# A change to a kernel

A Trainium2 kernel in raw Bass. Each change is traced through the code before it is run; then its result is given, and at the end why.

## The inputs

From the reference program:

~~~python
kernel_name = 'mk_flamingo_gated_d1_seqx_r8_f94d82'
~~~

The reference program's inputs, by name, type and shape:

~~~text
x: float32 [64, 128, 128]
ctx_1024: float32 [64, 77, 128]
g_xattn: float32 [1]
g_ffn: float32 [1]
L0_xattn_Wk: float32 [128, 128]
L0_xattn_Wq: float32 [128, 128]
L0_xattn_Wv: float32 [128, 128]
L0_ffn_sim_matrix: float32 [128, 16]
L0_ffn_gates: float32 [16]
L0_ffn_q_proj: float32 [16, 128, 128]
L0_ffn_k_proj: float32 [16, 128, 128]
L0_ffn_v_proj: float32 [16, 128, 128]
L0_ffn_o_proj: float32 [16, 128, 128]
~~~

## The kernel

This version passes the check below. Parts that the changes do not touch are left out, as marked.

~~~python
from contextlib import ExitStack
import concourse.bass as bass
from concourse import mybir
ALU = mybir.AluOpType
ACT = mybir.ActivationFunctionType
F32 = mybir.dt.float32
F16 = mybir.dt.float16
U32 = mybir.dt.uint32
I32 = mybir.dt.int32
AX_X = mybir.AxisListType.X
P = 128
G = 4
Q, K, V, O = range(4)
EPS = 1e-5
X_UP = 4096.0
W_UP = 16384.0
W_SLOTS = 4
F_SLOTS = 4
Z_SLOTS = 8
LEAD = 4
O_READY = 7
O_FIRST = 11
GATE_STEPS = 12
EXP_AT = 8
Q_LOW_DVE = (0, 4, 11, 12)
O_LOW_DVE = (1, 6, 9)
def flamingo_gated_moe_attention(nc, x, ctx_in, g_xattn, g_ffn, Wk, Wq, Wv, sim_matrix, gates,
                                 q_proj, k_proj, v_proj, o_proj, out):
    B, T, C = x.shape
    _, S, _ = ctx_in.shape
    E = sim_matrix.shape[1]
    assert T == P and C == P and E == 16 and B % G == 0
    NG = B // G
    N = G * P
    LOOP = (3, NG - 3)
    X_LOADS = [0, G, 2 * G, B // 4, B // 2, 3 * B // 4, B]
    RSQRT_C = float(P) ** -0.5
    PAIRS = E // 2
    with ExitStack() as ctx:
        def sb(name, shape, dt=F32):
            return ctx.enter_context(nc.sbuf_tensor(name, shape, dt))
        def psum(name):
            return ctx.enter_context(nc.psum_tensor(name, [P, N], F32))
        def sem(name):
            return ctx.enter_context(nc.semaphore(name))
# ... lines 46 to 57 left out
        ident = sb("ident", [P, P])
        ones = sb("ones", [P, P])
# ... lines 60 to 63 left out
        gx = sb("gx", [P, 1])
        gf = sb("gf", [P, 1])
        tanh_x = sb("tanh_x", [P, 1])
        tanh_f = sb("tanh_f", [P, 1])
        exp_0 = sb("exp_0", [P, 1])
        gates_b = sb("gates_b", [P, E])
        sig = sb("sig", [P, E])
        sim_sb = sb("sim_sb", [P, E])
        sim_sq = sb("sim_sq", [P, E])
        sim_nrm = sb("sim_nrm", [P, E])
        sn = sb("sn", [P, E])
        wk_sb = sb("wk_sb", [P, P])
        wq_sb = sb("wq_sb", [P, P])
        wv_sb = sb("wv_sb", [P, P])
        m_kq = sb("m_kq", [P, P])
        wvT = sb("wvT", [P, P])
        wmax = sb("wmax", [P, 4])
        wmax_t = sb("wmax_t", [4, 1])
        wmax_d = sb("wmax_d", [4, 4])
        wmax_all = sb("wmax_all", [P, 4])
        w_pow = sb("w_pow", [P, 4])
        w_up = sb("w_up", [P, 4])
        score_scale = sb("score_scale", [P, 1])
        out_scale = sb("out_scale", [P, 1])
# ... lines 88 to 94 left out
        kxT = sb("kxT", [P, G * S])
# ... lines 96 to 122 left out
        w_rows = nc.dram_tensor("w_rows", [NG, E * G, P], F32, kind="Internal").ap()
# ... lines 124 to 134 left out
        acc = [psum("acc_q"), psum("acc_k"), psum("acc_v"), psum("acc_o")]
# ... lines 136 to 138 left out
        m1 = psum("m1")
# ... lines 140 to 142 left out
        small_in = sem("small_in")
# ... lines 144 to 146 left out
        consts = sem("consts")
        passed = sem("passed")
        tanh_done = sem("tanh_done")
        m_kq_done = sem("m_kq_done")
        wvT_done = sem("wvT_done")
        prep_pe = sem("prep_pe")
        prep_dve = sem("prep_dve")
        prep_chain = sem("prep_chain")
        wmax_done = sem("wmax_done")
        wmax_ps = sem("wmax_ps")
        hi_done = sem("hi_done")
        lo_done = sem("lo_done")
        nrm_root = sem("nrm_root")
        bn1_done = sem("bn1_done")
        rstd1_step = sem("rstd1_step")
        xn_done = sem("xn_done")
        xnT_ps = sem("xnT_ps")
# ... lines 164 to 166 left out
        kxT_ps = sem("kxT_ps")
        kxT_sb = sem("kxT_sb")
        xscore_ps = sem("xscore_ps")
# ... lines 170 to 223 left out
        def wait(eng, s, count):
            if not isinstance(count, int) or count > 0:
                eng.wait_ge(s, count)
        def plain(eng):
            eng.sem_inc(passed, 1)
        def cap(groups):
            return min(groups, NG) if isinstance(groups, int) else groups
        def has(g):
            return not isinstance(g, int) or 0 <= g < NG
        def passes(eng, body, loads=()):
            for i in range(-2, LOOP[0]):
                body(i)
            for load in loads:
                eng.wait_ge(load, 16)
            with eng.Fori(LOOP[0], LOOP[1]) as i:
                body(i)
            for i in range(LOOP[1], NG + 2):
                body(i)
        def zq_at(i, s):
            g, e = (i, s + LEAD) if s < E - LEAD else (i + 1, s - E + LEAD)
            return [(g, e)] if has(g) else []
        def zo_at(i, s):
            g, e = (i - 1, s - O_READY - 1) if s > O_READY else (i - 2, s + E - O_READY - 1)
            return [(g, e)] if has(g) else []
        def out_at(i, s):
            g, e = (i - 1, s - O_FIRST) if s >= O_FIRST else (i - 2, s + E - O_FIRST)
            return [(g, e)] if has(g) else []
        def wait_low(eng, g, e, on_dve, pool_sem, dve_sem):
            if e in on_dve:
                wait(eng, dve_sem, len(on_dve) * g + on_dve.index(e) + 1)
            else:
                n = E - len(on_dve)
                wait(eng, pool_sem, n * g + e - sum(d < e for d in on_dve) + 1)
        def wait_zq_low(eng, g, e):
            wait_low(eng, g, e, Q_LOW_DVE, zq_lo_pool, zq_lo_dve)
        def wait_zo_low(eng, g, e):
            wait_low(eng, g, e, O_LOW_DVE, zo_lo_pool, zo_lo_dve)
        def wait_used(eng, g, e, used, last):
            if e == E - 1:
                wait(eng, last, g + 1)
            else:
                wait(eng, used, (E - 1) * g + e + 1)
        def before(g, e, slots):
            return (g, e - slots) if e >= slots else (g - 1, E + e - slots)
        def rows(t, g, b):
            return t[:, bass.ds(G * g + b, 1), :].rearrange("p a c -> p (a c)")
        def tok(b):
            return slice(b * P, (b + 1) * P)
        HIGH_AT = [(-1, 2), (-1, 4), (-1, 8), (0, 1)]
        LOW_AT = [(-1, 7), (-1, 9), (-1, 10), (0, 3)]
        @block.sync
        def _(sp):
            x_v = x.rearrange("b n c -> n b c")
            c_v = ctx_in.rearrange("b s c -> s b c")
            o_v = out.rearrange("b n c -> n b c")
            def load_x(c):
                seqs = slice(X_LOADS[c], X_LOADS[c + 1])
                sp.dma_start(x_all[:, seqs, :], x_v[:, seqs, :]).then_inc(x_in[c], 16)
# ... lines 282 to 284 left out
            sp.dma_start(wk_sb[:], Wk).then_inc(kq_in, 16)
            for m, w in enumerate((q_proj, k_proj, v_proj, o_proj)):
                sp.dma_start(stage[:, m], w.rearrange("e c h -> c e h")).then_inc(proj_in[m], 16)
                if m == 0:
                    load_x(1)
            for c in range(2, len(X_LOADS) - 1):
                load_x(c)
            def load_context(g):
                sp.wait_ge(ctxT_ps, g)
                sp.dma_start(ctx_g[:], c_v[:, bass.ds(G * g, G), :]).then_inc(ctx_loaded, 16)
            def weight_rows(g):
                wait(sp, wT_sb, g + 1)
                sp.dma_start(w_rows[bass.ds(g, 1)].rearrange("a r n -> (a r) n"), wT[:]).then_inc(w_rows_in, 16)
                wait(sp, w_rows_in, 16 * g + 16)
                plain(sp)
            def spread(g, j, ring, done, full_done):
                wait(sp, full_done, E * g + 2 * (j - W_SLOTS + 1))
                src = w_rows[bass.ds(g, 1), 2 * G * j:2 * G * (j + 1), :].rearrange("a r n -> (a r n)")
                sp.dma_start(ring[:, j % W_SLOTS].rearrange("p e n -> p (e n)"),
                             src.partition_broadcast(P)).then_inc(done[j % W_SLOTS], 16)
            def spread_q(g, j):
                if has(g):
                    spread(g, j, wq_bc, wq_in, zq_full_done)
            def spread_o(g, j):
                if has(g):
                    if isinstance(g, int) and g == 0 and j == 0:
                        sp.wait_ge(lo_done, 4)
                    spread(g, j, wo_bc, wo_in, zo_full_done)
            def store(g):
                wait(sp, out_done, g + 1)
                sp.dma_start(o_v[:, bass.ds(G * g, G), :], x_all[:, bass.ds(G * g, G), :]).then_inc(out_stored, 16)
            def body(i):
                g1, g2, gc, gd = i + 2, i + 1, i - 1, i - 2
                for s in range(E):
                    if s % 2 == 1:
                        spread_o(gc, s // 2)
                    if s in (2, 4):
                        spread_q(i, PAIRS - 2 + s // 4)
                    if s == 7 and has(g1 + 1):
                        load_context(g1 + 1)
                    if s == 9 and has(g2):
                        weight_rows(g2)
                        for j in range(3):
                            spread_q(g2, j)
                    if s == 12:
                        spread_q(g2, 3)
                    if s == 13 and has(gd):
                        store(gd)
                    if s == 14:
                        spread_q(g2, 4)
                    if s == 15:
                        spread_q(g2, 5)
# ... lines 337 to 339 left out
        def _(pool):
            nc.gpsimd.memset(ident[:], 0.0).then_inc(pool_set, 1)
            nc.gpsimd.memset(ones[:], 1.0)
            nc.gpsimd.memset(w_new[:], 0.0)
            nc.gpsimd.memset(minus_half[:], -0.5)
            nc.gpsimd.memset(plus_half[:], 0.5)
            nc.gpsimd.iota(iota_i[:], pattern=[[1, E]], base=0, channel_multiplier=0).then_inc(pool_set, 1)
            pool.wait_ge(pool_set, 2)
            nc.gpsimd.affine_select(out=ident[:], in_=ident[:], compare_op=ALU.not_equal, fill=1.0, base=0,
                                    pattern=[[-1, P]], channel_multiplier=1).then_inc(consts, 1)
            def setup_norms():
                pool.wait_ge(prep_dve, 3)
                nc.gpsimd.tensor_tensor(sim_nrm[:], sim_sq[:], plus_half[:], ALU.pow).then_inc(nrm_root, 1)
            def first_rstd(g):
                wait(pool, bn1_done, 2 * g + 2)
                plain(pool)
                wait(pool, xn_done, g)
                plain(pool)
                nc.gpsimd.tensor_scalar(shift1[:], mv1[:, :, 0], -1.0, None, ALU.mult)
                nc.gpsimd.tensor_scalar(rstd1[:], mv1[:, :, 1], EPS, None, ALU.add).then_inc(rstd1_step, 1)
                wait(pool, rstd1_step, 3 * g + 1)
                nc.gpsimd.tensor_tensor(rstd1[:], rstd1[:], minus_half[:], ALU.pow).then_inc(rstd1_step, 1)
                wait(pool, rstd1_step, 3 * g + 2)
                nc.gpsimd.tensor_tensor(shift1[:], shift1[:], rstd1[:], ALU.mult).then_inc(rstd1_step, 1)
            def second_rstd(g):
                wait(pool, bn2_done, 2 * g + 2)
                plain(pool)
                wait(pool, x2_done, g)
                plain(pool)
                nc.gpsimd.tensor_scalar(shift2[:], mv2[:, :, 0], -1.0, None, ALU.mult)
                nc.gpsimd.tensor_scalar(rstd2[:], mv2[:, :, 1], EPS, None, ALU.add).then_inc(rstd2_step, 1)
                wait(pool, rstd2_step, 3 * g + 1)
                nc.gpsimd.tensor_tensor(rstd2[:], rstd2[:], minus_half[:], ALU.pow).then_inc(rstd2_step, 1)
                wait(pool, rstd2_step, 3 * g + 2)
                nc.gpsimd.tensor_tensor(shift2[:], shift2[:], rstd2[:], ALU.mult).then_inc(rstd2_step, 1)
            def second_norm(g):
                wait(pool, rnorm_done, g)
                plain(pool)
                nc.gpsimd.tensor_scalar(norm2[:], mv2[:, :, 1], float(C), None, ALU.mult).then_inc(norm_step, 1)
                wait(pool, norm_step, 3 * g + 1)
                nc.gpsimd.tensor_tensor(norm2[:], norm2[:], plus_half[:, 0:G], ALU.pow).then_inc(norm_step, 1)
                wait(pool, norm_step, 3 * g + 2)
                nc.gpsimd.tensor_tensor(norm2[:], norm2[:], rstd2[:], ALU.mult).then_inc(norm_step, 1)
            def zq_low(g, e):
                wait(pool, zq_hi_done, E * g + e + 1)
                nc.gpsimd.tensor_tensor(zq[:, 1, e % Z_SLOTS, :], zq_full[:, e % F_SLOTS, :],
                                        zq[:, 0, e % Z_SLOTS, :], ALU.subtract).then_inc(zq_lo_pool, 1)
            def zo_low(g, e):
                wait(pool, zo_hi_done, E * g + e + 1)
                nc.gpsimd.tensor_tensor(zo[:, 1, e % Z_SLOTS, :], zo_full[:, e % F_SLOTS, :],
                                        zo[:, 0, e % Z_SLOTS, :], ALU.subtract).then_inc(zo_lo_pool, 1)
            def body(i):
                g1, g2 = i + 2, i + 1
                if isinstance(i, int) and i == -2:
                    first_rstd(0)
                    setup_norms()
                for s in range(E):
                    if s == 0 and has(g2):
                        second_rstd(g2)
                    for g, e in zq_at(i, s):
                        if e not in Q_LOW_DVE:
                            zq_low(g, e)
                    for g, e in zo_at(i, s):
                        if e not in O_LOW_DVE:
                            zo_low(g, e)
                    if s == 1 and has(g2):
                        second_norm(g2)
                    if s == 11 and has(g1 + 1):
                        first_rstd(g1 + 1)
            passes(pool, body)
        @block.scalar
        def _(act):
            act.dma_start(gx[:], g_xattn.partition_broadcast(P)).then_inc(small_in, 16)
            act.dma_start(gf[:], g_ffn.partition_broadcast(P)).then_inc(small_in, 16)
            act.dma_start(gates_b[:], gates.partition_broadcast(P)).then_inc(small_in, 16)
            act.dma_start(wv_sb[:], Wv).then_inc(small_in, 16)
            act.dma_start(sim_sb[:], sim_matrix).then_inc(small_in, 16)
            act.wait_ge(small_in, 16 * 5)
            nc.scalar.activation(sig[:], gates_b[:], ACT.Sigmoid)
            nc.scalar.activation(tanh_x[:], gx[:], ACT.Tanh)
            nc.scalar.activation(tanh_f[:], gf[:], ACT.Tanh).then_inc(tanh_done, 1)
            act.wait_ge(tanh_done, 1)
            nc.scalar.activation(exp_0[:], tanh_f[:], ACT.Exp)
            act.wait_ge(prep_pe, 2)
            nc.scalar.activation(m_kq[:], acc[Q][:, 0:P], ACT.Copy).then_inc(m_kq_done, 1)
            nc.scalar.activation(wvT[:], acc[K][:, 0:P], ACT.Copy, scale=tanh_x[:]).then_inc(wvT_done, 1)
            def weight_high(m):
                act.wait_ge(prep_dve, 5)
                nc.scalar.activation(w_hi[:, m], stage[:, m], ACT.Copy, scale=w_up[:, m:m + 1]).then_inc(hi_done, 1)
            def zq_high(g, e):
                wait(act, zq_full_done, E * g + e + 1)
                wait_used(act, *before(g, e, Z_SLOTS), zq_used, acc_ps[V])
                nc.scalar.activation(zq[:, 0, e % Z_SLOTS, :], zq_full[:, e % F_SLOTS, :],
                                     ACT.Copy).then_inc(zq_hi_done, 1)
            def zo_high(g, e):
                if isinstance(g, int) and g == 0 and e == 0:
                    act.wait_ge(lo_done, 4)
                wait(act, zo_full_done, E * g + e + 1)
                wait_used(act, *before(g, e, Z_SLOTS), zo_used, acc_ps[O])
                nc.scalar.activation(zo[:, 0, e % Z_SLOTS, :], zo_full[:, e % F_SLOTS, :],
                                     ACT.Copy).then_inc(zo_hi_done, 1)
            def body(i):
                g1, g2, gc, gd = i + 2, i + 1, i - 1, i - 2
                for s in range(E):
                    if s == E - 1 and has(i):
                        wait(act, cscore_ps, i)
                        wait(act, v_tok_ps, i)
                        for m, dst in enumerate((qT, kT, vT)):
                            wait(act, acc_ps[m], i + 1)
                            nc.scalar.activation(dst[:], acc[m][:], ACT.Copy,
                                                 scale=1.0 / (X_UP * W_UP)).then_inc(acc_sb[m], 1)
                    for g, e in zq_at(i, s):
                        zq_high(g, e)
# ... lines 453 to 475 left out
                    if s == 2 and has(g2):
                        wait(act, x2T_ps, g2 + 1)
                        wait(act, x2T_moved, g2)
                        wait(act, logit_ps, g2)
                        nc.scalar.activation(x2T[:], m0[:], ACT.Copy, scale=X_UP).then_inc(x2T_sb, 1)
                    if s == 3 and has(g1):
                        wait(act, rstd1_step, 3 * g1 + 3)
                        wait(act, xnT_ps, g1)
                        for b in range(G):
# ... lines 485 to 487 left out
                    if s == 4 and has(gc):
                        wait(act, cpT_ps, gc + 1)
                        wait(act, oT_ps, gc)
                        nc.scalar.activation(pcT[:], m1[:], ACT.Copy).then_inc(cpT_sb, 1)
                    if s == 5 and has(g1):
                        wait(act, xnT_ps, g1 + 1)
                        wait(act, xscore_ps, g1)
                        nc.scalar.activation(xnT[:], m0[:], ACT.Copy).then_inc(xnT_sb, 1)
                    if s == 5 and has(g2):
                        wait(act, gate_arg_done, g2 + 1)
                        nc.scalar.activation(gate_e[:], gate_arg[:], ACT.Exp).then_inc(gate_exp, 1)
                    if s == 6 and has(g1):
                        wait(act, ctxT_ps, g1 + 1)
                        wait(act, vx_ps, g1)
                        nc.scalar.activation(ctxT[:], m1[:, 0:G * S], ACT.Copy).then_inc(ctxT_sb, 1)
                    if s == 7 and has(g1):
                        wait(act, kxT_ps, g1 + 1)
                        wait(act, xscore_ps, g1)
                        nc.scalar.activation(kxT[:], m1[:, 0:G * S], ACT.Copy, scale=RSQRT_C).then_inc(kxT_sb, 1)
                    if s == 8 and has(g2):
                        wait(act, wT_ps, g2 + 1)
                        wait(act, w_rows_in, 16 * g2)
                        nc.scalar.activation(wT[:], m0[0:E * G, 0:P], ACT.Copy).then_inc(wT_sb, 1)
                    if s == 10 and has(gd):
                        wait(act, acc_ps[O], gd + 1)
                        wait(act, out_tok_ps, gd)
                        nc.scalar.activation(outT[:], acc[O][:], ACT.Copy).then_inc(acc_sb[O], 1)
                    if s == 10 and has(g1):
                        wait(act, xmax_done, g1 + 1)
# ... lines 517 to 527 left out
                    if s == 11 and has(g2):
                        wait(act, x2T_sb, g2 + 1)
                        wait(act, zq_full_done, E * g2)
                        nc.scalar.activation(x2T_p[:], x2T[:], ACT.Copy).then_inc(x2T_moved, 1)
                    if s == 12 and has(g1):
                        wait(act, pxT_ps, g1 + 1)
                        wait(act, att_ps, g1)
                        nc.scalar.activation(pxT[:], m1[0:S, :], ACT.Copy).then_inc(pxT_sb, 1)
                    if isinstance(i, int) and (i, s) in HIGH_AT:
                        weight_high(HIGH_AT.index((i, s)))
            passes(act, body)
        @block.vector
        def _(dve):
            def stats(g, src, bn, mv, done):
                plain(dve)
                for b in range(G):
                    last = nc.vector.bn_stats(bn[:, b, :], rows(src, g, b))
                last.then_inc(done, 1)
                wait(dve, done, 2 * g + 1)
                plain(dve)
                for b in range(G):
                    last = nc.vector.bn_aggr(mv[:, b, :], bn[:, b, :])
                last.then_inc(done, 1)
            def setup():
                dve.wait_ge(small_in, 16 * 5)
                nc.vector.tensor_tensor(sim_sq[:], sim_sb[:], sim_sb[:], ALU.mult).then_inc(prep_dve, 1)
                dve.wait_ge(consts, 1)
                nc.vector.tensor_copy(iota_f[:], iota_i[:]).then_inc(prep_dve, 1)
                dve.wait_ge(prep_pe, 3)
                nc.vector.tensor_copy(sim_sq[:], acc[V][:, 0:E]).then_inc(prep_dve, 1)
            def weight_max(m):
                dve.wait_ge(proj_in[m], 16)
                nc.vector.tensor_reduce(wmax[:, m:m + 1], stage[:, m].rearrange("p e h -> p (e h)"), AX_X,
                                        ALU.max, apply_absolute_value=True).then_inc(wmax_done, 1)
            def setup_weights():
                dve.wait_ge(nrm_root, 1)
                step = prep_chain
                nc.vector.tensor_scalar(sim_nrm[:], sim_nrm[:], 1e-12, None, ALU.max).then_inc(step, 1)
                dve.wait_ge(step, 1)
                nc.vector.reciprocal(sim_nrm[:], sim_nrm[:]).then_inc(step, 1)
                dve.wait_ge(step, 2)
                nc.vector.tensor_tensor(sn[:], sim_sb[:], sim_nrm[:], ALU.mult).then_inc(prep_dve, 1)
                dve.wait_ge(wmax_ps, 1)
                nc.vector.tensor_reduce(wmax_t[:], acc[V][0:4, 0:P], AX_X, ALU.max).then_inc(step, 1)
                dve.wait_ge(step, 3)
                nc.vector.tensor_scalar(wmax_d[:], ident[0:4, 0:4], wmax_t[:], None, ALU.mult).then_inc(step, 1)
                dve.wait_ge(wmax_ps, 2)
                nc.vector.tensor_scalar(wmax_all[:], acc[K][:, 0:4], 2.0 ** -60, 2.0 ** 60, ALU.max,
                                        ALU.min).then_inc(step, 1)
                dve.wait_ge(step, 5)
                nc.vector.tensor_scalar(w_pow[:].bitcast(U32), wmax_all[:].bitcast(U32), 0x7F800000, None,
                                        ALU.bitwise_and).then_inc(step, 1)
                dve.wait_ge(step, 6)
                nc.vector.reciprocal(w_up[:], w_pow[:]).then_inc(step, 1)
                nc.vector.tensor_scalar(score_scale[:], w_pow[:, Q:Q + 1], w_pow[:, K:K + 1], RSQRT_C,
                                        ALU.mult, ALU.mult)
                nc.vector.tensor_scalar(out_scale[:], w_pow[:, V:V + 1], w_pow[:, O:O + 1], 1.0 / W_UP,
                                        ALU.mult, ALU.mult).then_inc(step, 1)
                dve.wait_ge(step, 8)
                nc.vector.tensor_scalar(w_up[:], w_up[:], W_UP, None, ALU.mult).then_inc(prep_dve, 1)
                dve.wait_ge(tanh_done, 1)
                nc.vector.tensor_scalar(out_scale[:], out_scale[:], tanh_f[:], None, ALU.mult).then_inc(prep_dve, 1)
            def weight_low(m):
                dve.wait_ge(hi_done, m + 1)
                nc.vector.scalar_tensor_tensor(
                    out=w_lo[:, m].rearrange("p e h -> p (e h)"), in0=stage[:, m].rearrange("p e h -> p (e h)"),
                    scalar=w_up[:, m:m + 1], in1=w_hi[:, m].rearrange("p e h -> p (e h)"),
                    op0=ALU.mult, op1=ALU.subtract).then_inc(lo_done, 1)
            def gate_logits(g):
                def link(ins, n):
                    ins.then_inc(gate_step, 1)
                    dve.wait_ge(gate_step, GATE_STEPS * g + n)
# ... lines 600 to 612 left out
                def link(ins, n):
                    ins.then_inc(gate_step, 1)
                    dve.wait_ge(gate_step, GATE_STEPS * g + n)
# ... lines 616 to 633 left out
            def gate_softmax(g):
                def link(ins, n):
                    ins.then_inc(gate_step, 1)
                    dve.wait_ge(gate_step, GATE_STEPS * g + n)
                wait(dve, gate_exp, g + 1)
                link(nc.vector.tensor_tensor(mask[:], gate_e[:], mask[:], ALU.mult), EXP_AT + 1)
                link(nc.vector.reduce_sum(wsum[:], mask[:], AX_X), EXP_AT + 2)
                link(nc.vector.reciprocal(wsum[:], wsum[:]), EXP_AT + 3)
                wait(dve, wT_ps, g)
                nc.vector.tensor_tensor(w_new[:, 0].rearrange("p e b -> p b e"), mask[:],
                                        wsum[:].unsqueeze(2).broadcast_to([P, G, E]), ALU.mult).then_inc(w_ready, 1)
                dve.sem_inc(gate_step, 1)
            def zq_scale(g, e):
                if e == 0:
                    wait(dve, x2T_moved, g + 1)
                if e % 2 == 0:
                    j = e // 2
                    wait(dve, wq_in[j % W_SLOTS], 16 * (PAIRS // W_SLOTS * g + j // W_SLOTS + 1))
                wait_zq_low(dve, *before(g, e, F_SLOTS))
                nc.vector.tensor_tensor(zq_full[:, e % F_SLOTS, :], wq_bc[:, e // 2 % W_SLOTS, e % 2], x2T_p[:],
                                        ALU.mult).then_inc(zq_full_done, 1)
            def zo_scale(g, e):
                if e == 0:
                    wait(dve, oT_ps, g + 1)
                if e % 2 == 0:
                    j = e // 2
                    wait(dve, wo_in[j % W_SLOTS], 16 * (PAIRS // W_SLOTS * g + j // W_SLOTS + 1))
                wait_zo_low(dve, *before(g, e, F_SLOTS))
                nc.vector.tensor_tensor(zo_full[:, e % F_SLOTS, :], wo_bc[:, e // 2 % W_SLOTS, e % 2], oT_p[:],
                                        ALU.mult).then_inc(zo_full_done, 1)
            def zq_low(g, e):
                wait(dve, zq_hi_done, E * g + e + 1)
                nc.vector.tensor_tensor(zq[:, 1, e % Z_SLOTS, :], zq_full[:, e % F_SLOTS, :],
                                        zq[:, 0, e % Z_SLOTS, :], ALU.subtract).then_inc(zq_lo_dve, 1)
            def zo_low(g, e):
                wait(dve, zo_hi_done, E * g + e + 1)
                nc.vector.tensor_tensor(zo[:, 1, e % Z_SLOTS, :], zo_full[:, e % F_SLOTS, :],
                                        zo[:, 0, e % Z_SLOTS, :], ALU.subtract).then_inc(zo_lo_dve, 1)
            def first_stats(g):
                if isinstance(g, int):
                    dve.wait_ge(x_in[max(c for c, first in enumerate(X_LOADS) if first <= g * G)], 16)
                wait(dve, rstd1_step, 3 * g)
                stats(g, x_all, bn1, mv1, bn1_done)
            def body(i):
                g1, g2, gc, gd = i + 2, i + 1, i - 1, i - 2
                first, second = isinstance(i, int) and i == -2, isinstance(i, int) and i == -1
                if first:
                    first_stats(0)
                    setup()
                    weight_max(Q)
                for s in range(E):
                    for g, e in zq_at(i, s):
                        zq_scale(g, e)
# ... lines 687 to 711 left out
                    if s == 9 and has(g1):
                        wait(dve, xscore_ps, g1 + 1)
                        wait(dve, xexp_done, g1)
                        nc.vector.tensor_reduce(nmax_x[:], m1[:, 0:G * S].rearrange("p (b t) -> p b t", b=G),
                                                AX_X, ALU.max, negate=True).then_inc(xmax_done, 1)
                    if s == 9 and first:
                        weight_max(K)
                    if s == 10 and has(g1 + 1):
                        first_stats(g1 + 1)
                    if s == 11 and has(g1):
                        wait(dve, xexp_done, g1 + 1)
                        nc.vector.reciprocal(rsum_x[:], sum_x[:]).then_inc(rsum_x_done, 1)
                    if s == 11 and first:
                        weight_max(V)
                    if s == 12 and has(gd):
                        wait(dve, out_tok_ps, gd + 1)
# ... lines 728 to 749 left out
                        wait(dve, norm_step, 3 * g1)
                        stats(g1, x_all, bn2, mv2, bn2_done)
                    if s == 15 and first:
                        weight_max(O)
                        setup_weights()
                    for g, e in zq_at(i, s):
                        if e in Q_LOW_DVE:
                            zq_low(g, e)
                    for g, e in zo_at(i, s):
                        if e in O_LOW_DVE:
                            zo_low(g, e)
                    if isinstance(i, int) and (i, s) in LOW_AT:
                        weight_low(LOW_AT.index((i, s)))
            passes(dve, body, x_in)
        @block.tensor
        def _(pe):
            pe.wait_ge(kq_in, 16 * 2)
            nc.tensor.matmul(acc[Q][:, 0:P], wk_sb[:], wq_sb[:], start=True, stop=True).then_inc(prep_pe, 1)
            pe.wait_ge(consts, 1)
            pe.wait_ge(small_in, 16 * 5)
            nc.tensor.transpose(acc[K][:, 0:P], wv_sb[:], ident[:]).then_inc(prep_pe, 1)
            pe.wait_ge(prep_dve, 1)
            nc.tensor.matmul(acc[V][:, 0:E], ones[:], sim_sq[:], start=True, stop=True).then_inc(prep_pe, 1)
            def share_weight_max():
                pe.wait_ge(wmax_done, 4)
                pe.wait_ge(prep_dve, 3)
                nc.tensor.transpose(acc[V][0:4, 0:P], wmax[:], ident[:]).then_inc(wmax_ps, 1)
                pe.wait_ge(prep_chain, 4)
                pe.wait_ge(wvT_done, 1)
                nc.tensor.matmul(acc[K][:, 0:4], ones[0:4, :], wmax_d[:], start=True, stop=True).then_inc(wmax_ps, 1)
            def experts(i, s):
                if isinstance(i, int) and i == 0 and s == 0:
                    pe.wait_ge(lo_done, 3)
                    pe.wait_ge(wmax_ps, 2)
                    pe.wait_ge(prep_chain, 5)
                wait_zq_low(pe, i, s)
                for m in (Q, K, V):
                    if s == 0:
                        wait(pe, acc_sb[m], i)
                    for n, (w, half) in enumerate(((w_hi, 0), (w_lo, 0), (w_hi, 1))):
                        last = nc.tensor.matmul(acc[m][:], w[:, m, s, :], zq[:, half, s % Z_SLOTS, :],
                                                start=(s == 0 and n == 0), stop=(s == E - 1 and n == 2))
                        if (m, n) in SMALL_AT:
                            small_product(i, s, SMALL_AT.index((m, n)))
                    if s == E - 1:
                        last.then_inc(acc_ps[m], 1)
                if s < E - 1:
                    last.then_inc(zq_used, 1)
            def out_expert(g, e):
                if isinstance(g, int) and g == 0 and e == 0:
                    pe.wait_ge(lo_done, 4)
                wait_zo_low(pe, g, e)
                if e == 0:
                    wait(pe, acc_sb[O], g)
                for n, (w, half) in enumerate(((w_hi, 0), (w_lo, 0), (w_hi, 1))):
                    last = nc.tensor.matmul(acc[O][:], w[:, O, e, :], zo[:, half, e % Z_SLOTS, :],
                                            start=(e == 0 and n == 0), stop=(e == E - 1 and n == 2))
                last.then_inc(acc_ps[O] if e == E - 1 else zo_used, 1)
            SMALL_AT = [(Q, 1), (K, 0), (K, 2), (V, 1)]
            def small_product(i, s, b):
                g1, g2 = i + 2, i + 1
                if s == 4 and has(g2):
                    if b == 0:
                        if isinstance(i, int) and i == -1:
                            pe.wait_ge(prep_dve, 4)
                        wait(pe, x2T_sb, g2 + 1)
                    last = nc.tensor.matmul(m0[:, b * E:(b + 1) * E], x2T[:, tok(b)], sn[:],
                                            start=True, stop=True)
                    if b == G - 1:
                        last.then_inc(logit_ps, 1)
                if s == 9 and has(g1):
                    if b == 0:
                        wait(pe, xnT_sb, g1 + 1)
                        wait(pe, kxT_sb, g1 + 1)
                    last = nc.tensor.matmul(m1[:, b * S:(b + 1) * S], xnT[:, tok(b)],
                                            kxT[:, b * S:(b + 1) * S], start=True, stop=True)
                    if b == G - 1:
                        last.then_inc(xscore_ps, 1)
            def body(i):
                g1, g2, gc, gd = i + 2, i + 1, i - 1, i - 2
                if isinstance(i, int) and i == -1:
                    share_weight_max()
                for s in range(E):
                    if has(i):
                        experts(i, s)
                    else:
                        for b in range(G):
                            small_product(i, s, b)
                    for g, e in out_at(i, s):
# ... lines 839 to 862 left out
                        for b in range(G):
                            last = nc.tensor.transpose(m1[:, tok(b)], pc[:, b, :], ident[:])
                        last.then_inc(cpT_ps, 1)
                    if s == 5 and has(g1):
                        wait(pe, xn_done, g1 + 1)
                        wait(pe, logit_read, cap(i + 2))
                        for b in range(G):
                            last = nc.tensor.transpose(m0[:, tok(b)], xn[:, b, :], ident[:])
                        last.then_inc(xnT_ps, 1)
                    if s == O_READY and has(gc):
                        wait(pe, v_tok_sb, gc + 1)
                        wait(pe, cpT_sb, gc + 1)
                        wait(pe, zo_full_done, E * gc)
# ... lines 876 to 923 left out
                            last = nc.tensor.matmul(m1[:, tok(b)], pxT[:, tok(b)], vx[:, tok(b)],
                                                    start=True, stop=True)
                        last.then_inc(att_ps, 1)
            passes(pe, body)
_INS = ['x', 'ctx_1024', 'g_xattn', 'g_ffn', 'L0_xattn_Wk', 'L0_xattn_Wq', 'L0_xattn_Wv', 'L0_ffn_sim_matrix',
        'L0_ffn_gates', 'L0_ffn_q_proj', 'L0_ffn_k_proj', 'L0_ffn_v_proj', 'L0_ffn_o_proj']
def kernel(**inputs):
# ... lines 931 to 936 left out
    for name in _INS:
        a = _np.ascontiguousarray(inputs[name])
        arrays[f"in_{name}_dram"] = a
        args.append(nc.dram_tensor(f"in_{name}_dram", a.shape, _mybir.dt.from_np(a.dtype), kind="ExternalInput").ap())
    out = nc.dram_tensor("out_dram", arrays["in_x_dram"].shape, _mybir.dt.float32, kind="ExternalOutput").ap()
# ... lines 942 to 945 left out
~~~

## The check

Each version is built for the chip and then run in the instruction-level simulator with its race detector on. The run must end, and the outputs must be finite and agree with the reference within bounds. A version can fail by a data race, a semaphore race, a deadlock, NaN or inf, wrong values, a read of memory that it has not written, or a refusal by the build. The simulator fills memory that was never written with NaN and refuses most reads of bytes that still belong to an earlier tile.

## Change 1, to the kernel above

~~~diff
--- before.py
+++ after.py
@@ -157,6 +157,8 @@
         hi_done = sem("hi_done")
         lo_done = sem("lo_done")
         nrm_root = sem("nrm_root")
+        nrm_step = sem("nrm_step")
+        out_prep = sem("out_prep")
         bn1_done = sem("bn1_done")
         rstd1_step = sem("rstd1_step")
         xn_done = sem("xn_done")
@@ -269,8 +271,8 @@
             return t[:, bass.ds(G * g + b, 1), :].rearrange("p a c -> p (a c)")
         def tok(b):
             return slice(b * P, (b + 1) * P)
-        HIGH_AT = [(-1, 2), (-1, 4), (-1, 8), (0, 1)]
-        LOW_AT = [(-1, 7), (-1, 9), (-1, 10), (0, 3)]
+        HIGH_AT = [(-2, 15), (-2, 15), (-1, 2), (0, 7)]
+        LOW_AT = [(-2, 15), (-1, 0), (-1, 6), (0, 9)]
         @block.sync
         def _(sp):
             x_v = x.rearrange("b n c -> n b c")
@@ -285,7 +287,7 @@
             sp.dma_start(wk_sb[:], Wk).then_inc(kq_in, 16)
             for m, w in enumerate((q_proj, k_proj, v_proj, o_proj)):
                 sp.dma_start(stage[:, m], w.rearrange("e c h -> c e h")).then_inc(proj_in[m], 16)
-                if m == 0:
+                if m == K:
                     load_x(1)
             for c in range(2, len(X_LOADS) - 1):
                 load_x(c)
@@ -341,6 +343,7 @@
             nc.gpsimd.memset(ident[:], 0.0).then_inc(pool_set, 1)
             nc.gpsimd.memset(ones[:], 1.0)
             nc.gpsimd.memset(w_new[:], 0.0)
+            nc.gpsimd.memset(wmax[:], 0.0)
             nc.gpsimd.memset(minus_half[:], -0.5)
             nc.gpsimd.memset(plus_half[:], 0.5)
             nc.gpsimd.iota(iota_i[:], pattern=[[1, E]], base=0, channel_multiplier=0).then_inc(pool_set, 1)
@@ -404,7 +407,9 @@
                             zo_low(g, e)
                     if s == 1 and has(g2):
                         second_norm(g2)
-                    if s == 11 and has(g1 + 1):
+                    if s == 1 and isinstance(i, int) and i == -1:
+                        first_rstd(g1)
+                    if s == 11 and has(g1 + 1) and not (isinstance(i, int) and i == -2):
                         first_rstd(g1 + 1)
             passes(pool, body)
         @block.scalar
@@ -414,17 +419,22 @@
             act.dma_start(gates_b[:], gates.partition_broadcast(P)).then_inc(small_in, 16)
             act.dma_start(wv_sb[:], Wv).then_inc(small_in, 16)
             act.dma_start(sim_sb[:], sim_matrix).then_inc(small_in, 16)
-            act.wait_ge(small_in, 16 * 5)
-            nc.scalar.activation(sig[:], gates_b[:], ACT.Sigmoid)
-            nc.scalar.activation(tanh_x[:], gx[:], ACT.Tanh)
-            nc.scalar.activation(tanh_f[:], gf[:], ACT.Tanh).then_inc(tanh_done, 1)
-            act.wait_ge(tanh_done, 1)
-            nc.scalar.activation(exp_0[:], tanh_f[:], ACT.Exp)
-            act.wait_ge(prep_pe, 2)
+            act.wait_ge(prep_pe, 1)
             nc.scalar.activation(m_kq[:], acc[Q][:, 0:P], ACT.Copy).then_inc(m_kq_done, 1)
-            nc.scalar.activation(wvT[:], acc[K][:, 0:P], ACT.Copy, scale=tanh_x[:]).then_inc(wvT_done, 1)
+            def setup():
+                act.wait_ge(small_in, 16 * 5)
+                nc.scalar.activation(sig[:], gates_b[:], ACT.Sigmoid)
+                nc.scalar.activation(tanh_x[:], gx[:], ACT.Tanh)
+                nc.scalar.activation(tanh_f[:], gf[:], ACT.Tanh).then_inc(tanh_done, 1)
+                act.wait_ge(tanh_done, 1)
+                act.wait_ge(prep_pe, 2)
+                nc.scalar.activation(wvT[:], acc[K][:, 0:P], ACT.Copy, scale=tanh_x[:]).then_inc(wvT_done, 1)
+                nc.scalar.activation(exp_0[:], tanh_f[:], ACT.Exp)
             def weight_high(m):
-                act.wait_ge(prep_dve, 5)
+                if m == O:
+                    act.wait_ge(out_prep, 1)
+                else:
+                    act.wait_ge(prep_dve, 5)
                 nc.scalar.activation(w_hi[:, m], stage[:, m], ACT.Copy, scale=w_up[:, m:m + 1]).then_inc(hi_done, 1)
             def zq_high(g, e):
                 wait(act, zq_full_done, E * g + e + 1)
@@ -438,8 +448,13 @@
                 wait_used(act, *before(g, e, Z_SLOTS), zo_used, acc_ps[O])
                 nc.scalar.activation(zo[:, 0, e % Z_SLOTS, :], zo_full[:, e % F_SLOTS, :],
                                      ACT.Copy).then_inc(zo_hi_done, 1)
+            def keys(g):
+                wait(act, kxT_ps, g + 1)
+                wait(act, xscore_ps, g)
+                nc.scalar.activation(kxT[:], m1[:, 0:G * S], ACT.Copy, scale=RSQRT_C).then_inc(kxT_sb, 1)
             def body(i):
                 g1, g2, gc, gd = i + 2, i + 1, i - 1, i - 2
+                first = isinstance(i, int) and i == -2
                 for s in range(E):
                     if s == E - 1 and has(i):
                         wait(act, cscore_ps, i)
@@ -478,7 +493,9 @@
                         wait(act, x2T_moved, g2)
                         wait(act, logit_ps, g2)
                         nc.scalar.activation(x2T[:], m0[:], ACT.Copy, scale=X_UP).then_inc(x2T_sb, 1)
-                    if s == 3 and has(g1):
+                    if s == (7 if first else 3) and has(g1):
+                        if first:
+                            keys(g1)
                         wait(act, rstd1_step, 3 * g1 + 3)
                         wait(act, xnT_ps, g1)
                         for b in range(G):
@@ -489,10 +506,12 @@
                         wait(act, cpT_ps, gc + 1)
                         wait(act, oT_ps, gc)
                         nc.scalar.activation(pcT[:], m1[:], ACT.Copy).then_inc(cpT_sb, 1)
-                    if s == 5 and has(g1):
+                    if s == (8 if first else 5) and has(g1):
                         wait(act, xnT_ps, g1 + 1)
                         wait(act, xscore_ps, g1)
                         nc.scalar.activation(xnT[:], m0[:], ACT.Copy).then_inc(xnT_sb, 1)
+                        if first:
+                            setup()
                     if s == 5 and has(g2):
                         wait(act, gate_arg_done, g2 + 1)
                         nc.scalar.activation(gate_e[:], gate_arg[:], ACT.Exp).then_inc(gate_exp, 1)
@@ -500,10 +519,8 @@
                         wait(act, ctxT_ps, g1 + 1)
                         wait(act, vx_ps, g1)
                         nc.scalar.activation(ctxT[:], m1[:, 0:G * S], ACT.Copy).then_inc(ctxT_sb, 1)
-                    if s == 7 and has(g1):
-                        wait(act, kxT_ps, g1 + 1)
-                        wait(act, xscore_ps, g1)
-                        nc.scalar.activation(kxT[:], m1[:, 0:G * S], ACT.Copy, scale=RSQRT_C).then_inc(kxT_sb, 1)
+                    if s == 7 and has(g1) and not first:
+                        keys(g1)
                     if s == 8 and has(g2):
                         wait(act, wT_ps, g2 + 1)
                         wait(act, w_rows_in, 16 * g2)
@@ -533,8 +550,9 @@
                         wait(act, pxT_ps, g1 + 1)
                         wait(act, att_ps, g1)
                         nc.scalar.activation(pxT[:], m1[0:S, :], ACT.Copy).then_inc(pxT_sb, 1)
-                    if isinstance(i, int) and (i, s) in HIGH_AT:
-                        weight_high(HIGH_AT.index((i, s)))
+                    for m, at in enumerate(HIGH_AT):
+                        if isinstance(i, int) and (i, s) == at:
+                            weight_high(m)
             passes(act, body)
         @block.vector
         def _(dve):
@@ -559,34 +577,41 @@
                 dve.wait_ge(proj_in[m], 16)
                 nc.vector.tensor_reduce(wmax[:, m:m + 1], stage[:, m].rearrange("p e h -> p (e h)"), AX_X,
                                         ALU.max, apply_absolute_value=True).then_inc(wmax_done, 1)
+            def setup_sims():
+                dve.wait_ge(nrm_root, 1)
+                nc.vector.tensor_scalar(sim_nrm[:], sim_nrm[:], 1e-12, None, ALU.max).then_inc(nrm_step, 1)
+                dve.wait_ge(nrm_step, 1)
+                nc.vector.reciprocal(sim_nrm[:], sim_nrm[:]).then_inc(nrm_step, 1)
+                dve.wait_ge(nrm_step, 2)
+                nc.vector.tensor_tensor(sn[:], sim_sb[:], sim_nrm[:], ALU.mult).then_inc(prep_dve, 1)
+            def share_max(turn, of):
+                step, n = prep_chain, 5 * turn
+                dve.wait_ge(wmax_ps, 2 * turn + 1)
+                nc.vector.tensor_reduce(wmax_t[:], acc[O][0:4, 0:P], AX_X, ALU.max).then_inc(step, 1)
+                dve.wait_ge(step, n + 1)
+                nc.vector.tensor_scalar(wmax_d[:], ident[0:4, 0:4], wmax_t[:], None, ALU.mult).then_inc(step, 1)
+                dve.wait_ge(wmax_ps, 2 * turn + 2)
+                nc.vector.tensor_scalar(wmax_all[:, of], acc[O][:, P:P + 4][:, of], 2.0 ** -60, 2.0 ** 60, ALU.max,
+                                        ALU.min).then_inc(step, 1)
+                dve.wait_ge(step, n + 3)
+                nc.vector.tensor_scalar(w_pow[:, of].bitcast(U32), wmax_all[:, of].bitcast(U32), 0x7F800000, None,
+                                        ALU.bitwise_and).then_inc(step, 1)
+                dve.wait_ge(step, n + 4)
+                nc.vector.reciprocal(w_up[:, of], w_pow[:, of]).then_inc(step, 1)
+                dve.wait_ge(step, n + 5)
             def setup_weights():
-                dve.wait_ge(nrm_root, 1)
-                step = prep_chain
-                nc.vector.tensor_scalar(sim_nrm[:], sim_nrm[:], 1e-12, None, ALU.max).then_inc(step, 1)
-                dve.wait_ge(step, 1)
-                nc.vector.reciprocal(sim_nrm[:], sim_nrm[:]).then_inc(step, 1)
-                dve.wait_ge(step, 2)
-                nc.vector.tensor_tensor(sn[:], sim_sb[:], sim_nrm[:], ALU.mult).then_inc(prep_dve, 1)
-                dve.wait_ge(wmax_ps, 1)
-                nc.vector.tensor_reduce(wmax_t[:], acc[V][0:4, 0:P], AX_X, ALU.max).then_inc(step, 1)
-                dve.wait_ge(step, 3)
-                nc.vector.tensor_scalar(wmax_d[:], ident[0:4, 0:4], wmax_t[:], None, ALU.mult).then_inc(step, 1)
-                dve.wait_ge(wmax_ps, 2)
-                nc.vector.tensor_scalar(wmax_all[:], acc[K][:, 0:4], 2.0 ** -60, 2.0 ** 60, ALU.max,
-                                        ALU.min).then_inc(step, 1)
-                dve.wait_ge(step, 5)
-                nc.vector.tensor_scalar(w_pow[:].bitcast(U32), wmax_all[:].bitcast(U32), 0x7F800000, None,
-                                        ALU.bitwise_and).then_inc(step, 1)
-                dve.wait_ge(step, 6)
-                nc.vector.reciprocal(w_up[:], w_pow[:]).then_inc(step, 1)
+                share_max(0, slice(Q, O))
+                nc.vector.tensor_scalar(w_up[:, Q:O], w_up[:, Q:O], W_UP, None, ALU.mult).then_inc(prep_dve, 1)
                 nc.vector.tensor_scalar(score_scale[:], w_pow[:, Q:Q + 1], w_pow[:, K:K + 1], RSQRT_C,
                                         ALU.mult, ALU.mult)
+            def setup_out():
+                share_max(1, slice(O, O + 1))
                 nc.vector.tensor_scalar(out_scale[:], w_pow[:, V:V + 1], w_pow[:, O:O + 1], 1.0 / W_UP,
-                                        ALU.mult, ALU.mult).then_inc(step, 1)
-                dve.wait_ge(step, 8)
-                nc.vector.tensor_scalar(w_up[:], w_up[:], W_UP, None, ALU.mult).then_inc(prep_dve, 1)
+                                        ALU.mult, ALU.mult)
+                nc.vector.tensor_scalar(w_up[:, O:O + 1], w_up[:, O:O + 1], W_UP, None, ALU.mult).then_inc(out_prep, 1)
+                dve.wait_ge(out_prep, 1)
                 dve.wait_ge(tanh_done, 1)
-                nc.vector.tensor_scalar(out_scale[:], out_scale[:], tanh_f[:], None, ALU.mult).then_inc(prep_dve, 1)
+                nc.vector.tensor_scalar(out_scale[:], out_scale[:], tanh_f[:], None, ALU.mult).then_inc(out_prep, 1)
             def weight_low(m):
                 dve.wait_ge(hi_done, m + 1)
                 nc.vector.scalar_tensor_tensor(
@@ -679,8 +704,9 @@
                 first, second = isinstance(i, int) and i == -2, isinstance(i, int) and i == -1
                 if first:
                     first_stats(0)
+                    weight_max(Q)
                     setup()
-                    weight_max(Q)
+                    weight_max(K)
                 for s in range(E):
                     for g, e in zq_at(i, s):
                         zq_scale(g, e)
@@ -715,13 +741,13 @@
                         nc.vector.tensor_reduce(nmax_x[:], m1[:, 0:G * S].rearrange("p (b t) -> p b t", b=G),
                                                 AX_X, ALU.max, negate=True).then_inc(xmax_done, 1)
                     if s == 9 and first:
-                        weight_max(K)
-                    if s == 10 and has(g1 + 1):
+                        setup_sims()
+                    if s == 10 and has(g1 + 1) and not first:
                         first_stats(g1 + 1)
                     if s == 11 and has(g1):
                         wait(dve, xexp_done, g1 + 1)
                         nc.vector.reciprocal(rsum_x[:], sum_x[:]).then_inc(rsum_x_done, 1)
-                    if s == 11 and first:
+                    if s == 10 and first:
                         weight_max(V)
                     if s == 12 and has(gd):
                         wait(dve, out_tok_ps, gd + 1)
@@ -750,38 +776,44 @@
                         wait(dve, norm_step, 3 * g1)
                         stats(g1, x_all, bn2, mv2, bn2_done)
                     if s == 15 and first:
+                        setup_weights()
+                        first_stats(g1 + 1)
+                    if s == 1 and isinstance(i, int) and i == 0:
                         weight_max(O)
-                        setup_weights()
+                    if s == 5 and isinstance(i, int) and i == 0:
+                        setup_out()
                     for g, e in zq_at(i, s):
                         if e in Q_LOW_DVE:
                             zq_low(g, e)
                     for g, e in zo_at(i, s):
                         if e in O_LOW_DVE:
                             zo_low(g, e)
-                    if isinstance(i, int) and (i, s) in LOW_AT:
-                        weight_low(LOW_AT.index((i, s)))
+                    for m, at in enumerate(LOW_AT):
+                        if isinstance(i, int) and (i, s) == at:
+                            weight_low(m)
             passes(dve, body, x_in)
         @block.tensor
         def _(pe):
             pe.wait_ge(kq_in, 16 * 2)
             nc.tensor.matmul(acc[Q][:, 0:P], wk_sb[:], wq_sb[:], start=True, stop=True).then_inc(prep_pe, 1)
             pe.wait_ge(consts, 1)
-            pe.wait_ge(small_in, 16 * 5)
-            nc.tensor.transpose(acc[K][:, 0:P], wv_sb[:], ident[:]).then_inc(prep_pe, 1)
-            pe.wait_ge(prep_dve, 1)
-            nc.tensor.matmul(acc[V][:, 0:E], ones[:], sim_sq[:], start=True, stop=True).then_inc(prep_pe, 1)
-            def share_weight_max():
-                pe.wait_ge(wmax_done, 4)
-                pe.wait_ge(prep_dve, 3)
-                nc.tensor.transpose(acc[V][0:4, 0:P], wmax[:], ident[:]).then_inc(wmax_ps, 1)
-                pe.wait_ge(prep_chain, 4)
-                pe.wait_ge(wvT_done, 1)
-                nc.tensor.matmul(acc[K][:, 0:4], ones[0:4, :], wmax_d[:], start=True, stop=True).then_inc(wmax_ps, 1)
+            def setup():
+                pe.wait_ge(small_in, 16 * 5)
+                nc.tensor.transpose(acc[K][:, 0:P], wv_sb[:], ident[:]).then_inc(prep_pe, 1)
+                pe.wait_ge(prep_dve, 1)
+                nc.tensor.matmul(acc[V][:, 0:E], ones[:], sim_sq[:], start=True, stop=True).then_inc(prep_pe, 1)
+            def share_weight_max(turn):
+                pe.wait_ge(wmax_done, 3 + turn)
+                pe.wait_ge(prep_chain, 5 * turn)
+                nc.tensor.transpose(acc[O][0:4, 0:P], wmax[:], ident[:]).then_inc(wmax_ps, 1)
+                pe.wait_ge(prep_chain, 5 * turn + 2)
+                nc.tensor.matmul(acc[O][:, P:P + 4], ones[0:4, :], wmax_d[:],
+                                 start=True, stop=True).then_inc(wmax_ps, 1)
             def experts(i, s):
                 if isinstance(i, int) and i == 0 and s == 0:
                     pe.wait_ge(lo_done, 3)
-                    pe.wait_ge(wmax_ps, 2)
-                    pe.wait_ge(prep_chain, 5)
+                    pe.wait_ge(prep_dve, 3)
+                    pe.wait_ge(wvT_done, 1)
                 wait_zq_low(pe, i, s)
                 for m in (Q, K, V):
                     if s == 0:
@@ -798,6 +830,7 @@
             def out_expert(g, e):
                 if isinstance(g, int) and g == 0 and e == 0:
                     pe.wait_ge(lo_done, 4)
+                    pe.wait_ge(prep_chain, 10)
                 wait_zo_low(pe, g, e)
                 if e == 0:
                     wait(pe, acc_sb[O], g)
@@ -827,11 +860,12 @@
                         last.then_inc(xscore_ps, 1)
             def body(i):
                 g1, g2, gc, gd = i + 2, i + 1, i - 1, i - 2
-                if isinstance(i, int) and i == -1:
-                    share_weight_max()
+                first = isinstance(i, int) and i == -2
                 for s in range(E):
                     if has(i):
                         experts(i, s)
+                        if isinstance(i, int) and i == 0 and s == 4:
+                            share_weight_max(1)
                     else:
                         for b in range(G):
                             small_product(i, s, b)
@@ -863,12 +897,14 @@
                         for b in range(G):
                             last = nc.tensor.transpose(m1[:, tok(b)], pc[:, b, :], ident[:])
                         last.then_inc(cpT_ps, 1)
-                    if s == 5 and has(g1):
+                    if s == (8 if first else 5) and has(g1):
                         wait(pe, xn_done, g1 + 1)
                         wait(pe, logit_read, cap(i + 2))
                         for b in range(G):
                             last = nc.tensor.transpose(m0[:, tok(b)], xn[:, b, :], ident[:])
                         last.then_inc(xnT_ps, 1)
+                        if first:
+                            setup()
                     if s == O_READY and has(gc):
                         wait(pe, v_tok_sb, gc + 1)
                         wait(pe, cpT_sb, gc + 1)
@@ -924,6 +960,8 @@
                             last = nc.tensor.matmul(m1[:, tok(b)], pxT[:, tok(b)], vx[:, tok(b)],
                                                     start=True, stop=True)
                         last.then_inc(att_ps, 1)
+                        if first:
+                            share_weight_max(0)
             passes(pe, body)
 _INS = ['x', 'ctx_1024', 'g_xattn', 'g_ffn', 'L0_xattn_Wk', 'L0_xattn_Wq', 'L0_xattn_Wv', 'L0_ffn_sim_matrix',
         'L0_ffn_gates', 'L0_ffn_q_proj', 'L0_ffn_k_proj', 'L0_ffn_v_proj', 'L0_ffn_o_proj']
~~~

### Trace

1. Hunks in order.
 - New semaphores `nrm_step`, `out_prep`.
 - `HIGH_AT`/`LOW_AT` moved earlier for Q, K, V; O moves later within body 0.
 - SP: `load_x(1)` is issued after the K projection.
 - Pool: new `memset(wmax[:], 0.0)`; `first_rstd(1)` moves from body -2 to body -1, step 1.
 - ACT: only the `m_kq` copy stays up front; gates, tanh, `wvT` and `exp_0` go in `setup()`, called at body -2, step 8. `keys` is factored out, the first norm moves to step 7, and `weight_high(O)` waits on `out_prep`.
 - DVE: `setup_weights` splits into `setup_sims`, `share_max`, `setup_weights`, `setup_out`. `weight_max(Q)` moves before `setup()`, K comes after it, V at step 10, O at body 0 step 1.
 - PE: the `wvT` and sims products become `setup()` at body -2 step 8. `share_weight_max(turn)` now uses bank `acc[O]`, turn 0 at body -2 step 14 and turn 1 at body 0 step 4. Gates in `experts` and `out_expert` change.

2. Start-up cycle. Does DVE `setup()`, waiting `prep_pe` 3, block what PE needs to reach step 8? DVE first runs `first_stats(0)`, giving `bn1_done` 2. Pool runs `first_rstd(0)`, giving `rstd1_step` 3. ACT at step 7 makes `xn`, and PE at step 8 transposes and enters `setup()`. That needs `small_in` 80 and `prep_dve` 1, which is the first DVE setup instruction. No printed DVE loop item is needed before that. PE lines 876 to 923 (the `vx` product among them) are left out, so the place of the `wvT` reader is not visible.

3. ACT side of the same point. `xnT_ps` 1, then the `xnT` copy, then `setup()` with `prep_pe` 2. PE increments it right after `xnT_ps`. `tanh_x` precedes the incremented `tanh_f` on a FIFO queue, and `tanh_done` 1 is waited for before `wvT` reads it. `exp_0` comes later still. No cycle here.

4. `prep_dve` values: `sim_sq` 1, `iota_f` 2, `acc[V]` copy 3, `sn` 4 at body -2 step 9, `w_up[:, Q:O]` 5 at step 15. `weight_high` of Q, K, V waits for 5. Logits wait for 4. `experts` waits for 3 and `wvT_done`, which cover the earlier reads of `acc[V]` and `acc[K]`; `m_kq_done` precedes `wvT_done` on ACT, covering `acc[Q]`. These numbers agree.

5. `prep_chain`, turn 0: `wmax_t` 1, `wmax_d` 2, `wmax_all` 3, `w_pow` 4, `w_up` 5. Turn 1 gives 6 to 10, and the waits are n+1, n+3, n+4, n+5 with n = 5. PE waits 0 then 2, later 5 then 7. The ones-matmul into `acc[O][:, P:P+4]` follows the reduce that read this bank, since 2 implies 1. The next transpose waits for 5, past the `wmax_all` read. `out_expert` waits for 10. Could PE write and DVE read share the bank at once? DVE reads only after `wmax_ps` 1, 2, 3 or 4, and PE writes only after the chain value that follows that read. The bank is ordered.

6. Turn 1 liveness. PE at body 0, after `experts(0, 4)`, waits for `wmax_done` 4. DVE does `weight_max(O)` at step 1, needing only what steps 0 and 1 need and `proj_in[O]`, an SP DMA. `zq` expert 4 is scaled and lowered by DVE at step 0. DVE at step 5 waits for `wmax_ps` 3. Its `zq_scale(0, 9)` needs low part 5 from Pool, whose high part ACT makes at step 1 with no freed slot needed. ACT reaches step 7 and waits for `out_prep` 1, given at DVE step 5. `weight_low(O)` at step 9 waits for `hi_done` 4. `zo` expert 0 starts in body 1. No hang shows.

7. `HIGH_AT` has (-2, 15) twice; the loop over `enumerate` emits both m = 0 and m = 1, so `hi_done` is 1, 2, then 3 at (-1, 2), 4 at (0, 7). `LOW_AT` waits m+1 each time, on ACT steps at or before it. DVE at (-2, 15) does `weight_low(Q)` after `setup_weights`, so `prep_dve` 5 is already given.

8. The first group-1 statistics. DVE runs `first_stats(1)` at (-2, 15), waiting for `rstd1_step` 3; Pool runs `first_rstd(1)` at (-1, 1) with `bn1_done` 4 and `xn_done` 1; ACT uses it at (-1, 3). From body -1 step 10 on, group 2 follows the old path. Counts hold.

9. The new memset. Who else writes `wmax`, and what orders it? Pool issues `nc.gpsimd.memset(wmax[:], 0.0)` over all four columns. It has no increment of its own; the first published point after it is `iota`'s `pool_set`, then `consts` through `affine_select`. DVE writes `wmax[:, 0:1]` in `weight_max(Q)`.

10. DVE waits before that write, from the queue's beginning: `first_stats(0)` waits `x_in[0]` 16 (a DMA) and `rstd1_step` 0, which `wait` drops. `stats` waits `bn1_done` 1, DVE's own. `weight_max(Q)` waits `proj_in[0]` 16, an SP DMA. The wait on Pool's setup, `dve.wait_ge(consts, 1)`, sits inside `setup()`, now one call later. In the old order it stood ahead, though there was no memset then.

11. Could an indirect path close it? The printed SP loads are issued without any wait on Pool; lines 282 to 284 are left out, between load definitions and the `wk_sb` load, and nothing printed ties them to the memset. Pool's `first_rstd(0)` waits on DVE's `bn1_done`, the opposite direction and after the memset, so it orders nothing for this pair. The engines are independent and synchronize only by semaphores, as the Trainium skill's "The Big Picture" states. If the memset landed late it would erase column Q. The full-range Pool write and the DVE write of column 0 are therefore unordered on 128 partitions.

12. The other columns: K is written after `setup()`, hence after `consts`; V and O later. Turn 0's transpose reads column O, zeroed, and PE has waited `consts`. Only column Q is exposed. By time the memset likely wins, since the projection DMA is long, so values would probably be right, but the ordering is absent.

13. Weighing: the semaphore arithmetic, `acc[O]` sharing and liveness close on printed lines. The fault met first, with no printed wait against it, is the write-write pair on `wmax[:, 0:1]` between Pool's memset and DVE's `weight_max(Q)`. The race detector is forecast to report it; the remaining doubt is whether it judges by ordering or by actual overlap.

Verdict before the run: it fails with a data race (chance of passing: 17 in 100).

### Result

The version failed with a data race.

~~~text
RaceCondition: Single-core race (core 0)
WRITE(wmax) without proper synchronization with prior op WRITE(wmax) which is Pool instruction #8, but this WRITE is only synchronized with Pool instructions through #4.
Prior Instruction I-479 :  PL Memset out=[dt.float32@wmax_set:[[4, 128], [1, 4]]] mode=Const constant=0 
Current Instruction I-2516 : DVE TensorReduce wait:S[proj_in0]>=16 out=[dt.float32@wmax_set:[[4, 128], [1, 1]]] in=[dt.float32@stage_set:[[8192, 128], [1, 2048]]] op=AluOpType.max axis=AxisListType.X apply_absolute_value=True  update:S[wmax_done]++1
~~~

## Why change 1 failed

Another version passed the same check. Against the failing version:

~~~diff
--- before.py
+++ after.py
@@ -704,6 +704,7 @@
                 first, second = isinstance(i, int) and i == -2, isinstance(i, int) and i == -1
                 if first:
                     first_stats(0)
+                    dve.wait_ge(consts, 1)
                     weight_max(Q)
                     setup()
                     weight_max(K)
~~~

Change 1 adds `nc.gpsimd.memset(wmax[:], 0.0)` on Pool and moves DVE's `weight_max(Q)` ahead of `setup()`, which holds `dve.wait_ge(consts, 1)`. Before its reduce writes `wmax[:, 0:1]`, DVE's printed waits are `x_in[0]`, its own `bn1_done` and `proj_in[0]`. None of them follows the memset.

The message names this pair: Pool #8 (I-479) against DVE I-2516, which is ordered only through Pool #4. The memset is the fourth in the printed Pool block, so #4 likely lies before the block's first memset.

The original kernel had no such memset, and its `weight_max(Q)` stood after `setup()`.

The repair puts `dve.wait_ge(consts, 1)` before `weight_max(Q)`. `consts` is raised by the `affine_select`, issued after `pool.wait_ge(pool_set, 2)`, whose second count comes from the `iota` that follows the memset. This orders the two writes, so it is a cure.

The rule comes from the message and from the Trainium skill's "The Big Picture": engines run in parallel and synchronize only through semaphores. A chip has the same hazard: a late memset would zero column Q, and the Q scale would be wrong. The long projection DMA makes that unlikely; not run.

The trace in hindsight. The forecast was right. Steps 9 to 11 decided it: they name the unpublished memset, list DVE's waits, and show `consts` standing one call too late. Step 12 rightly limits the exposure to column Q.

Step 1's "turn 0 at body -2 step 14" is a guess, since the condition around the call lies in left-out lines. Step 2 rests partly on left-out PE lines, as it says, and step 11 on the left-out lines 282 to 284.

The result settles step 13's doubt: the detector judged by missing ordering. The repaired version's pass agrees with the closures in steps 2 to 8 in the simulator.

To carry over. When a change adds an initializing memset on one engine and also moves another engine's write of that buffer ahead of a setup call, check which wait inside that call ordered the two engines and whether it still comes first.
